# A change to a kernel

A Trainium2 kernel in raw Bass. Each change is traced through the code before it is run; then its result is given, and at the end why.

## The inputs

The reference program's inputs, by name, type and shape:

~~~text
L0_attn_x: float32 [8, 512, 128]
L0_attn_Wq: float32 [128, 128]
L0_attn_bq: float32 [128]
L0_attn_Wk: float32 [128, 128]
L0_attn_bk: float32 [128]
L0_attn_Wv: float32 [128, 128]
L0_attn_bv: float32 [128]
L0_attn_Wo: float32 [128, 128]
L0_attn_bo: float32 [128]
L0_ffn_gate_w: float32 [8, 128]
L0_ffn_gate_b: float32 [8]
L0_ffn_w1: float32 [8, 128, 176]
L0_ffn_b1: float32 [8, 176]
L0_ffn_w3: float32 [8, 128, 176]
L0_ffn_b3: float32 [8, 176]
L0_ffn_w2: float32 [8, 176, 128]
L0_ffn_b2: float32 [8, 128]
L0_ffn_sw1: float32 [128, 176]
L0_ffn_sb1: float32 [176]
L0_ffn_sw3: float32 [128, 176]
L0_ffn_sb3: float32 [176]
L0_ffn_sw2: float32 [176, 128]
L0_ffn_sb2: float32 [128]
L0_c: float32 [8, 128]
L0_wmod: float32 [128, 768]
~~~

## The kernel

This version passes the check below. Parts that the changes do not touch are left out, as marked.

~~~python
from contextlib import ExitStack
import concourse.bass as bass
from concourse import mybir
F32 = mybir.dt.float32
BF16 = mybir.dt.bfloat16
U32 = mybir.dt.uint32
ALU = mybir.AluOpType
ACT = mybir.ActivationFunctionType
AX_X = mybir.AxisListType.X
P = 128
B, N, D = 8, 512, 128
NH, DH, TOP = 16, 8, 32
NQ = N // P
E, HID = 8, 176
FT = -(-(E + 1) * HID // P)
SCALE = DH ** -0.5
# ... lines 17 to 29 stand in the diff
def after(eng, sem, value):
    if isinstance(value, int) and value <= 0:
        return
    eng.wait_ge(sem, value)
def apart(eng, sem, value):
    after(eng, sem, value)
    if not isinstance(value, int):
        eng.nop(nofuse=True)
def build_program(nc, x_d, weights, parts_d, out_d):
    ctx = ExitStack()
    with ctx:
        def sb(name, shape, dt=F32):
            return ctx.enter_context(nc.sbuf_tensor(name, shape, dt))
# ... lines 43 to 46 left out
        W = {}
        for name, ap in weights.items():
# ... lines 49 to 55 stand in the diff
        mod = sb("mod", [P, 6, B])
        g_sign = sb("g_sign", [P, 2, B])
        g_neg = sb("g_neg", [P, 2, B])
# ... lines 59 to 64 stand in the diff
        meanvar = sb("meanvar", [P, 2, NQ, 2])
# ... lines 66 to 70 left out
        xn2 = sb("xn2", [P, NQ, D])
        hT = sb("hT", [P, N])
        KQ = sb("KQ", [P, 2, N])
# ... lines 74 to 89 stand in the diff
        h2T = sb("h2T", [P, N])
        rmax = sb("rmax", [P, NQ])
        rdif = sb("rdif", [P, NQ, E])
        rexp = sb("rexp", [P, NQ, E])
        rs = sb("rs", [P, NQ])
        rinv = sb("rinv", [P, NQ])
        rscore = sb("rscore", [P, NQ, E])
        rbias = sb("rbias", [P, NQ, E])
        rtop = sb("rtop", [P, NQ, 8])
        ridx = sb("ridx", [P, NQ, 8], U32)
        ridf = sb("ridf", [P, NQ, 2])
        rhit = sb("rhit", [P, 2, NQ, E])
# ... lines 102 to 117 left out
        pS = ps("pS", [P, NC_ * 512])
        pT = ps("pT", [P, 512])
        F0 = ps("F0", [P, 512])
# ... lines 121 to 131 stand in the diff
            log_full rsub_done rexp_done route rw_done rwT_full rwT_done
            up1_full up3_full gate_full a_done c_done u_done t_done t1_done r_done v_done h_done w2_done
            y_full z_done zT_full fin_done norm_step sub_step pool_step1_in pool_step1 pool_step2"""
        s = {n: sem("s_" + n) for n in names.split()}
        stacked = [sem(f"s_stacked{hp}") for hp in range(NH // 2)]
# ... lines 137 to 141 left out
        def _(sp):
# ... lines 143 to 151 left out
            def store_parts(bb):
                for hp in range(NH // 2):
                    after(sp, stacked[hp], 64 * bb)
                for side, split in enumerate(("k_split", "q_split")):
                    sp.wait_ge(s[split], bb + 1)
                    for a in range(3):
                        n = min(3, PAIRS - 3 * a)
                        src = PART[:, side, 0:n, :] if side == 0 else \
                            PART[:, side, a:a + 1, :].to_broadcast([P, n, N])
                        sp.dma_start(parts_d[side, 3 * a:3 * a + n, :, :].rearrange("t p n -> p t n"), src)\
                            .then_inc(s["parts_stored"], 16)
# ... lines 163 to 169 stand in the diff
                            sp.dma_start(dst[64 * e:64 * e + 64, hp, :], parts_d[side, :, rows:rows + DH, :])\
                                .then_inc(stacked[hp], 16)
            def batch(b, old, next_x, prep):
# ... lines 173 to 199 left out
            sp.wait_ge(s["stored"], 16 * B)
        n_attn_loads = 16 * (len(weights) - len(ffn_names))
        n_ffn_loads = 16 * len(ffn_names)
# ... lines 203 to 208 stand in the diff
            pool.memset(rw[:, :, E:E + 1], 1.0).then_inc(s["rw_ready"], 1)
            pool.memset(rw[:, :, WHOLE + E:WHOLE + E + 1], 1.0).then_inc(s["rw_ready"], 1)
# ... lines 211 to 216 stand in the diff
                pool.wait_ge(s[step], 3 * bb + 1)
                pool.tensor_tensor(rstd[:, ln, :], veps[:, ln, :], minus_half[:, :], ALU.pow).then_inc(s[step], 1)
                pool.wait_ge(s[step], 3 * bb + 2)
# ... lines 220 to 229 stand in the diff
                pool.wait_ge(s[evac], bb + 1)
                pool.tensor_tensor(KQ[:, side, :], KQ[:, side, :], PART[:, side, 0, :], ALU.subtract)\
                    .then_inc(s["split_step"], 1)
                apart(pool, s["split_step"], at + 1)
                pool.tensor_copy(PART[:, side, 1, :], KQ[:, side, :]).then_inc(s["split_step"], 1)
                pool.wait_ge(s["split_step"], at + 2)
                pool.tensor_tensor(PART[:, side, 2, :], KQ[:, side, :], PART[:, side, 1, :], ALU.subtract)\
                    .then_inc(s[done], 1)
            def split_weights(b):
                whole = rw[:, :, WHOLE:WHOLE + E]
                apart(pool, s["rw_done"], b + 1)
                steps = (lambda: pool.tensor_copy(rhb[:, 0, :, :], whole),
                         lambda: pool.tensor_copy(rw[:, :, 0:E], rhb[:, 0, :, :]),
                         lambda: pool.tensor_tensor(rrem[:, :, :], whole, rhb[:, 0, :, :], ALU.subtract),
                         lambda: pool.tensor_copy(rhb[:, 1, :, :], rrem[:, :, :]),
                         lambda: pool.tensor_copy(rw[:, :, E + 1:2 * E + 1], rhb[:, 1, :, :]),
                         lambda: pool.tensor_tensor(rw[:, :, 2 * E + 2:3 * E + 2], rrem[:, :, :], rhb[:, 1, :, :],
                                                    ALU.subtract))
                for i, step in enumerate(steps):
# ... lines 249 to 259 stand in the diff
                pool.tensor_tensor(fu[:, tp, :], fa[:, tp, :], fc[:, tp, :], ALU.mult).then_inc(s["u_done"], 1)
                apart(pool, s["t_done"], T + 1)
                pool.tensor_scalar(ft1[:, tp, :], ft[:, tp, :], 1.0, 1.0, ALU.add, ALU.mult).then_inc(s["t1_done"], 1)
            def weigh(T, tp):
                pool.wait_ge(s["r_done"], T + 1)
# ... lines 265 to 309 stand in the diff
            weigh(FT * (B - 1), 0)
            with pool.Fori(0, (FT - 1) // 2) as i:
                for j in range(2):
                    T = FT * (B - 1) + 1 + 2 * i + j
                    gate_product(T, 1 - j)
# ... lines 315 to 341 stand in the diff
                for q in range(NQ):
# ... lines 343 to 365 stand in the diff
                dve.tensor_tensor(osum[:, :, :], x2[:, :, :], F1[:, :].rearrange("p (q d) -> p q d", q=NQ),
                                  ALU.add).then_inc(s["fin_done"], 1)
# ... lines 368 to 374 left out
            def logits_minus_max(b):
                logits = F1[:, 0:NQ * E].rearrange("p (q e) -> p q e", q=NQ)
                dve.wait_ge(s["log_full"], b + 1)
                dve.tensor_reduce(rmax[:, :], logits, AX_X, ALU.max).then_inc(s["route"], 1)
                dve.wait_ge(s["route"], ROUTE * b + 1)
                dve.tensor_tensor(rdif[:, :, :], logits, rmax[:, :].unsqueeze(2).to_broadcast([P, NQ, E]),
# ... lines 381 to 451 stand in the diff
            link(dve.tensor_scalar(c_half[:, :], W["cT"][:, :], 0.5, None, ALU.mult))
# ... lines 453 to 469 left out
            with dve.Fori(2, B - 1) as b:
# ... lines 471 to 512 stand in the diff
                    .then_inc(s["a_done"], 1)
            def linear_3(T, t, tp):
                act.wait_ge(s["up3_full"], T + 1)
                act.activation(fc[:, tp, :], F1[:, :], ACT.Identity, bias=W["b3"][:, bass.ds(t, 1)])\
                    .then_inc(s["c_done"], 1)
# ... lines 518 to 557 left out
            def norm_2(b):
                layer_norm(1, x2, xn2, b, "rstd2", "ln2_done")
                act.wait_ge(s["ln2T_full"], b + 1)
                act.activation(h2T[:, :], F0[:, :], ACT.Identity, bias=mod[:, 3, bass.ds(b, 1)],
                               scale=mod[:, 4, bass.ds(b, 1)]).then_inc(s["h2T_done"], 1)
# ... lines 563 to 565 left out
            def route_rows(b):
                act.wait_ge(s["rwT_full"], b + 1)
                act.activation(rwTb[:, :], F0[0:3 * (E + 1), :], ACT.Copy)
                act.activation(rwT[WHOLE:WHOLE + E + 1, :], F0[WHOLE:WHOLE + E + 1, :], ACT.Copy)\
                    .then_inc(s["rwT_done"], 1)
# ... lines 571 to 621 stand in the diff
                    modulate_1(b + 1)
# ... lines 623 to 638 stand in the diff
            act.wait_ge(s["setup_dve"], SETUP_DVE)
            modulate_1(0)
# ... lines 641 to 653 stand in the diff
            router_exp(B - 1)
            linear_maps(FT * (B - 1), 0, 0)
# ... lines 656 to 663 left out
        def _(pe):
            def four_transposes(dst, src):
                for q in range(NQ):
                    ins = pe.transpose(dst[:, P * q:P * q + P], src[:, q, :] if len(src.shape) == 3
# ... lines 668 to 702 stand in the diff
                transposes(1)
                product(0)
                yield
# ... lines 706 to 712 stand in the diff
            def project_kq(bb):
                pe.wait_ge(s["hT_done"], bb + 1)
                pe.matmul(F0[:, :], W["wkT"][:, :], hT[:, :], start=True, stop=True).then_inc(s["k_full"], 1)
                pe.matmul(F1[:, :], W["wqT"][:, :], hT[:, :], start=True, stop=True).then_inc(s["q_full"], 1)
            def project_v(bb):
                for q in range(NQ):
# ... lines 719 to 728 stand in the diff
                four_transposes(F0, yT).then_inc(s["att_full"], 1)
            def norm_2_and_logits(b):
                pe.wait_ge(s["ln2_done"], b + 1)
                four_transposes(F0, xn2).then_inc(s["ln2T_full"], 1)
                pe.wait_ge(s["h2T_done"], b + 1)
                for q in range(NQ):
                    ins = pe.matmul(F1[:, E * q:E * q + E], h2T[:, P * q:P * q + P], W["gwT"][:, :], start=True, stop=True)
# ... lines 736 to 761 left out
            def expert_tile(b, t):
                T = FT * b + t
                pe.wait_ge(s["r_done"], T)
                up1(T, t)
                yield
                pe.wait_ge(s["c_done"], T)
                up3(T, t)
                yield
                down(T - 1, t - 1)
                yield
                weights_of(T, t)
                yield
# ... lines 774 to 782 left out
            def experts_out(b):
# ... lines 784 to 787 left out
                four_transposes(F1, zT).then_inc(s["zT_full"], 1)
            def run(*pieces):
                for _ in zip(*pieces, strict=True):
                    pass
            def batch(b, prep, ffn, old):
# ... lines 793 to 800 stand in the diff
                        scores(b + 1, 0)
                    if ffn:
# ... lines 803 to 806 left out
                    if h == FIRST_FFN_HEAD:
                        if prep:
# ... lines 809 to 811 left out
# ... lines 812 to 824 stand in the diff
                            pe.wait_ge(s["r_done"], FT * (b - 1))
# ... lines 826 to 834 left out
            pe.matmul(F0[:, 6 * B:6 * B + 1], W["woT"][:, :], W["bv"][:, :], start=True, stop=True)\
                .then_inc(s["setup_pe"], 1)
# ... lines 837 to 843 stand in the diff
            pe.wait_ge(s["sel_ready"], 1)
            batch(1, True, True, False)
# ... lines 846 to 852 stand in the diff
# ... lines 853 to 859 left out
def kernel(**inputs):
# ... lines 861 to 875 left out
    for e in range(E + 1):
        sel[e, e * HID:(e + 1) * HID] = 0.5
# ... lines 878 to 884 stand in the diff
        "iota": np.tile(np.arange(E, dtype=np.float32)[None], (P, 1)),
        "w1": hidden(a["L0_ffn_w1"], a["L0_ffn_sw1"]), "w3": hidden(a["L0_ffn_w3"], a["L0_ffn_sw3"]), "w2": w2,
        "b1": hidden_col(a["L0_ffn_b1"], a["L0_ffn_sb1"]), "b3": hidden_col(a["L0_ffn_b3"], a["L0_ffn_sb3"]),
        "b2": np.pad(b2, ((WHOLE, 0), (0, 0))), "sel": np.tile(sel, (3, 1)),
# ... lines 889 to 901 left out
~~~

## The check

Each version is built for the chip and then run in the instruction-level simulator with its race detector on. The run must end, and the outputs must be finite and agree with the reference within bounds. A version can fail by a data race, a semaphore race, a deadlock, NaN or inf, wrong values, a read of memory that it has not written, or a refusal by the build. The simulator fills memory that was never written with NaN and refuses most reads of bytes that still belong to an earlier tile.

## Change 1, to the kernel above

~~~diff
--- before.py
+++ after.py
@@ -17,13 +17,31 @@
 EPS = 1e-5
 MASKED = -1e30
 TAKEN = -1e38
-TILES = ((3, 0), (2, 512), (0, 896), (1, 1024))
-COLS = sum(P * (q + 1) for q, _ in TILES)
-CHUNK_OF = (0, 1, 1, 2)
-CHUNKS = ((0, 512), (512, 1024), (1024, 1280))
+QH, QL = 4, P // 4
+NG = NH // QH
+STEPS = 4
+TILES = tuple((15 - 2 * s, 14 - 2 * s, 2 * s + 1, 2 * s) for s in range(STEPS))
+KEYS = tuple(tuple(QL * (j + 1) for j in step) for step in TILES)
+AT = tuple(tuple(sum(n[:k]) for k in range(4)) for n in KEYS)
+COLS = sum(KEYS[0])
+NC_ = 3
+CHUNK_OF = (0, 1, 2, 2)
+PS_AT = tuple((0, 512, 1024, 1024 + n[2]) for n in KEYS)
+BLOCKS = tuple(tuple(j // 4 + 1 for j in step) for step in TILES)
+BLOCK_AT = tuple(tuple(sum(n[:k]) for k in range(4)) for n in BLOCKS)
+NB = sum(BLOCKS[0])
+BLOCK_CHUNKS = tuple(((0, n[0]), (n[0], n[0] + n[1]), (n[0] + n[1], NB)) for n in BLOCKS)
+SEARCHED = (3, 4, 4, 4)
 PAIRS = 8
-NC_ = len(CHUNKS)
-SEARCH = 2 * 4 * len(TILES)
+ROUNDS = TOP // 8
+def search_count(s, r, replaced, k):
+    n = SEARCHED[s]
+    return (0 if r == 0 else 4 + n + 2 * n * (r - 1)) + ((4 if r == 0 else n) if replaced else 0) + k + 1
+SEARCH = tuple(search_count(s, ROUNDS - 1, True, SEARCHED[s] - 1) for s in range(STEPS))
+def before(counts, G, s):
+    if s < 0:
+        G, s = G - 1, s + STEPS
+    return sum(counts) * G + sum(counts[:s])
 ROUTE = 12
 WHOLE = 32
 FIRST_FFN_HEAD = NH - FT
@@ -49,7 +67,8 @@
             W[name] = sb("w_" + name, list(ap.shape))
         ident = W["ident"]
         identb = sb("identb", [P, P], BF16)
-        cmaskb = sb("cmaskb", [P, P], BF16)
+        rowsb = sb("rowsb", [P, 2], BF16)
+        cmaskb = sb("cmaskb", [P, QL], BF16)
         c_tanh = sb("c_tanh", [P, B])
         c_half = sb("c_half", [P, B])
         c_silu = sb("c_silu", [P, B])
@@ -59,6 +78,7 @@
         bo_all = sb("bo_all", [P, 1])
         ga_bo = sb("ga_bo", [P, B])
         minus_half = sb("minus_half", [P, NQ])
+        minus_one = sb("minus_one", [P, 4 * STEPS])
         xin = sb("xin", [P, NQ, D])
         xres = sb("xres", [P, NQ, D])
         stats = sb("stats", [P, 2, NQ, 6])
@@ -74,16 +94,20 @@
         PART = sb("PART", [P, 2, 3, N], BF16)
         KS = sb("KS", [P, NH // 2, N], BF16)
         QS = sb("QS", [P, NH // 2, N], BF16)
+        QB = sb("QB", [P, 2, 2, N // QL, P], BF16)
         VX = sb("VX", [P, NQ, NH, DH + 1])
         S = sb("S", [P, 2, COLS])
         WORK = sb("WORK", [P, 2, COLS])
-        TOPV = sb("TOPV", [P, 2, NQ, TOP])
-        NMAX = sb("NMAX", [P, 2, NQ])
-        E1 = sb("E1", [P, 2, COLS])
+        TOPV = sb("TOPV", [P, 2, 4, TOP])
+        NMAX = sb("NMAX", [P, 2, 4])
+        E1 = sb("E1", [P, STEPS, NB * P])
         E2 = sb("E2", [P, 2, COLS])
-        PT = sb("PT", [P, COLS])
-        rsum = sb("rsum", [P, NQ, NH])
-        osb = sb("osb", [P, NQ, NH, DH])
+        PT = sb("PT", [P, NB * P])
+        OW = QH * (DH + 1)
+        ORAW = sb("ORAW", [P, 4 * STEPS, OW])
+        rsum = sb("rsum", [P, 4 * STEPS])
+        onorm = sb("onorm", [P, 4 * STEPS, QH, DH])
+        osb = sb("osb", [P, 4 * STEPS, D])
         OT = sb("OT", [P, N])
         yT = sb("yT", [P, N])
         x2 = sb("x2", [P, NQ, D])
@@ -121,11 +145,9 @@
         F1 = ps("F1", [P, 512])
         pY = ps("pY", [P, 512])
         pO = ps("pO", [P, 512])
-        WO = NH * (DH + 1)
-        o_at = {3: pO[:, 0:WO], 2: pO[:, WO:2 * WO], 1: pO[:, 2 * WO:3 * WO], 0: pS[:, COLS:COLS + WO]}
         names = """w_loaded ffn_loaded xin_loaded xres_loaded stored
             const_ready vx_ones rw_ready setup_act setup_dve setup_pe
-            scores scopied nmax_done e1_done e2_done search p_done pt_full pt_evac pv_done
+            scores scopied nmax_done e1_done e2_done search p_done pt_full pt_evac pv_done o_evac zeroed spread
             k_full q_full k_evac q_evac k_split q_split split_step parts_stored rsplit sel_ready v_full v_evac
             bn1 rstd1 ln1_done ln1T_full hT_done
             norm_done OT_full OT_evac wo_full yT_done att_full res_done bn2 rstd2 ln2_done ln2T_full h2T_done
@@ -163,7 +185,7 @@
                 apart(sp, s["parts_stored"], 96 * (bb + 1))
             def load_stacks(bb):
                 for hp in range(NH // 2):
-                    after(sp, s["scores"], NC_ * (NH * (bb - 1) + 2 * hp + 2))
+                    after(sp, s["scores"], NC_ * (NH * (bb - 1) + QH * (hp // 2) + STEPS))
                     for side, dst in enumerate((KS, QS)):
                         for e in range(2):
                             rows = DH * (2 * hp + e)
@@ -203,6 +225,11 @@
         @block.gpsimd
         def _(pool):
             pool.memset(minus_half[:, :], -0.5).then_inc(s["const_ready"], 1)
+            pool.memset(minus_one[:, :], -1.0).then_inc(s["const_ready"], 1)
+            for g in range(2):
+                for p in range(2):
+                    own = QL * 2 * (1 - p)
+                    pool.memset(QB[:, g, p, :, own:own + 2 * QL], 0.0).then_inc(s["const_ready"], 1)
             pool.memset(VX[:, :, :, :], 1.0).then_inc(s["vx_ones"], 1)
             pool.memset(rw[:, :, :], 0.0).then_inc(s["rw_ready"], 1)
             pool.wait_ge(s["rw_ready"], 1)
@@ -211,6 +238,7 @@
             pool.wait_ge(s["w_loaded"], n_attn_loads)
             pool.tensor_copy(identb[:, :], ident[:, :]).then_inc(s["const_ready"], 1)
             pool.tensor_copy(cmaskb[:, :], W["cmask"][:, :]).then_inc(s["const_ready"], 1)
+            pool.tensor_copy(rowsb[:, :], W["rows"][:, :]).then_inc(s["const_ready"], 1)
             def rsqrt(ln, bb, bn, step, done):
                 apart(pool, s[bn], bb + 1)
                 pool.tensor_scalar(veps[:, ln, :], meanvar[:, ln, :, 1], EPS, 1.0, ALU.add, ALU.mult).then_inc(s[step], 1)
@@ -220,10 +248,35 @@
                 pool.tensor_tensor(mrs[:, ln, :], meanvar[:, ln, :, 0], rstd[:, ln, :], ALU.mult).then_inc(s[step], 1)
                 apart(pool, s[step], 3 * bb + 3)
                 pool.tensor_scalar(nmr[:, ln, :], mrs[:, ln, :], -1.0, 1.0, ALU.mult, ALU.mult).then_inc(s[done], 1)
-            def neg_max(H, par):
-                apart(pool, s["search"], SEARCH * H + len(TILES))
-                pool.tensor_scalar(NMAX[:, par, :], TOPV[:, par, :, 0], -SCALE, 1.0, ALU.mult,
+            def neg_max(G, st):
+                apart(pool, s["search"], before(SEARCH, G, st) + search_count(st, 0, False, 3))
+                pool.tensor_scalar(NMAX[:, st % 2, :], TOPV[:, st % 2, :, 0], -SCALE, 1.0, ALU.mult,
                                    ALU.mult).then_inc(s["nmax_done"], 1)
+            def spread(b, g, piece):
+                p, e = piece // 2, piece % 2
+                G = NG * b + g
+                own = QL * (2 * p + e)
+                if e == 0:
+                    pool.wait_ge(stacked[2 * g + p], 64 * (b + 1))
+                after(pool, s["scores"], NC_ * STEPS * (G - 1))
+                pool.tensor_tensor(QB[:, g % 2, p, :, own:own + QL],
+                                   QS[:, 2 * g + p, :].rearrange("r (j c) -> r j c", c=QL),
+                                   rowsb[:, e:e + 1].unsqueeze(2).to_broadcast([P, N // QL, QL]),
+                                   ALU.mult).then_inc(s["spread"], 1)
+            def normalise(b, g):
+                G = NG * b + g
+                pool.wait_ge(s["o_evac"], STEPS * (G + 1))
+                pool.tensor_tensor(rsum[:, :], ORAW[:, :, DH], minus_one[:, :], ALU.pow).then_inc(s["norm_step"], 1)
+                after(pool, s["OT_full"], b)
+                pool.wait_ge(s["norm_step"], 2 * G + 1)
+                pool.tensor_tensor(onorm[:, :, :, :], ORAW[:, :, :].rearrange("p k (e c) -> p k e c", e=QH)[:, :, :, 0:DH],
+                                   rsum[:, :].unsqueeze(2).unsqueeze(3).to_broadcast([P, 4 * STEPS, QH, DH]),
+                                   ALU.mult).then_inc(s["norm_step"], 1)
+                pool.wait_ge(s["norm_step"], 2 * G + 2)
+                pool.tensor_tensor(osb[:, :, QH * DH * g:QH * DH * g + QH * DH],
+                                   onorm[:, :, :, :].rearrange("p k e d -> p k (e d)"),
+                                   W["own"][:, :].unsqueeze(1).to_broadcast([P, 4 * STEPS, QH * DH]),
+                                   ALU.mult).then_inc(s["norm_done"], 1)
             def split(bb, side):
                 evac, done = (("k_evac", "k_split"), ("q_evac", "q_split"))[side]
                 at = 4 * bb + 2 * side
@@ -249,11 +302,11 @@
                     if i:
                         apart(pool, s["rsplit"], len(steps) * b + i)
                     step().then_inc(s["rsplit"], 1)
-            def keep_selected(H, par):
-                for k, (q, at) in enumerate(TILES):
-                    n = P * (q + 1)
-                    pool.wait_ge(s["e2_done"], 4 * H + k + 1)
-                    pool.tensor_tensor(E1[:, par, at:at + n], E1[:, par, at:at + n], E2[:, par, at:at + n],
+            def keep_selected(G, st):
+                for k in range(SEARCHED[st]):
+                    n, at, to = KEYS[st][k], AT[st][k], P * BLOCK_AT[st][k]
+                    pool.wait_ge(s["e2_done"], before(SEARCHED, G, st) + k + 1)
+                    pool.tensor_tensor(E1[:, st, to:to + n], E1[:, st, to:to + n], E2[:, st % 2, at:at + n],
                                        ALU.subtract).then_inc(s["p_done"], 1)
             def gate_product(T, tp):
                 pool.wait_ge(s["c_done"], T + 1)
@@ -265,45 +318,49 @@
                 pool.tensor_tensor(fv[:, tp, :], fu[:, tp, :], fr[:, tp, :], ALU.mult).then_inc(s["v_done"], 1)
                 pool.wait_ge(s["v_done"], T + 1)
                 pool.tensor_tensor(fh[:, tp, :], fv[:, tp, :], ft1[:, tp, :], ALU.mult).then_inc(s["h_done"], 1)
-            def head(b, h, ffn, par):
-                H = NH * b + h
-                neg_max(H, par)
-                if ffn:
-                    T = FT * (b - 1) + h - FIRST_FFN_HEAD
-                    tp = (par + FIRST_FFN_HEAD) % 2
-                    gate_product(T, tp)
-                    weigh(T, tp)
-                keep_selected(H, par)
             def batch(b, prep, ffn):
-                head(b, 0, False, 0)
-                head(b, 1, False, 1)
-                if ffn:
-                    rsqrt(1, b - 1, "bn2", "pool_step2", "rstd2")
-                if prep:
-                    rsqrt(0, b + 1, "bn1", "pool_step1", "rstd1")
-                head(b, 2, False, 0)
-                neg_max(NH * b + 3, 1)
-                if prep:
-                    split(b + 1, 0)
-                    split(b + 1, 1)
-                if ffn:
-                    gate_product(FT * (b - 1), 0)
-                keep_selected(NH * b + 3, 1)
-                if ffn:
-                    split_weights(b - 1)
-                    weigh(FT * (b - 1), 0)
-                with pool.Fori(2, NH // 2) as p:
-                    head(b, 2 * p, ffn, 0)
-                    head(b, 2 * p + 1, ffn, 1)
+                for h in range(NH):
+                    g, st = h // STEPS, h % STEPS
+                    G = NG * b + g
+                    T, tp = FT * (b - 1) + h - FIRST_FFN_HEAD, (h - FIRST_FFN_HEAD) % 2
+                    if ffn and h == 2:
+                        rsqrt(1, b - 1, "bn2", "pool_step2", "rstd2")
+                    if prep and h == 2:
+                        rsqrt(0, b + 1, "bn1", "pool_step1", "rstd1")
+                    neg_max(G, st)
+                    for piece in ((0,), (1, 2), (3,), ())[st]:
+                        if g < NG - 1:
+                            spread(b, g + 1, piece)
+                        elif prep:
+                            spread(b + 1, 0, piece)
+                    if prep and h == FIRST_FFN_HEAD:
+                        split(b + 1, 0)
+                        split(b + 1, 1)
+                    if ffn and h >= FIRST_FFN_HEAD:
+                        gate_product(T, tp)
+                        if h > FIRST_FFN_HEAD:
+                            weigh(T, tp)
+                    if st == 0 and g:
+                        normalise(b, g - 1)
+                    elif st == 0 and ffn:
+                        normalise(b - 1, NG - 1)
+                    keep_selected(G, st)
+                    if ffn and h == FIRST_FFN_HEAD:
+                        split_weights(b - 1)
+                        weigh(T, tp)
             rsqrt(0, 0, "bn1", "pool_step1", "rstd1")
             split(0, 0)
             split(0, 1)
             pool.wait_ge(s["ffn_loaded"], n_ffn_loads)
             pool.tensor_copy(selb[:, :], W["sel"][:, :]).then_inc(s["sel_ready"], 1)
+            pool.wait_ge(s["const_ready"], 9)
+            for piece in range(4):
+                spread(0, 0, piece)
             batch(0, True, False)
             with pool.Fori(1, B - 1) as b:
                 batch(b, True, True)
             batch(B - 1, False, True)
+            normalise(B - 1, NG - 1)
             rsqrt(1, B - 1, "bn2", "pool_step2", "rstd2")
             gate_product(FT * (B - 1), 0)
             split_weights(B - 1)
@@ -315,27 +372,28 @@
                     weigh(T, 1 - j)
         @block.vector
         def _(dve):
-            def head(b, h, par):
-                H = NH * b + h
-                for r in range(TOP // 8):
-                    for k, (q, at) in enumerate(TILES):
-                        n = P * (q + 1)
-                        src = (WORK if r else S)[:, par, at:at + n]
+            def step(b, g, st):
+                G, par, n_search = NG * b + g, st % 2, SEARCHED[st]
+                H = STEPS * G + st
+                start = before(SEARCH, G, st)
+                for r in range(ROUNDS):
+                    src = WORK if r else S
+                    for k in range(n_search if r else 4):
+                        n, at = KEYS[st][k], AT[st][k]
                         if r == 0:
                             if k == 0:
                                 apart(dve, s["nmax_done"], H - 1)
                             apart(dve, s["scopied"], NC_ * H + CHUNK_OF[k] + 1)
                         else:
-                            apart(dve, s["search"], SEARCH * H + 8 * r - 4 + k + 1)
-                        dve.max(TOPV[:, par, q, 8 * r:8 * r + 8], src).then_inc(s["search"], 1)
-                    for k, (q, at) in enumerate(TILES):
-                        n = P * (q + 1)
-                        src = (WORK if r else S)[:, par, at:at + n]
-                        if r == 0:
-                            apart(dve, s["e2_done"], 4 * (H - 2) + k + 1)
-                        apart(dve, s["search"], SEARCH * H + 8 * r + k + 1)
-                        dve.match_replace(out=WORK[:, par, at:at + n], in_to_replace=TOPV[:, par, q, 8 * r:8 * r + 8],
-                                          in_values=src, imm_value=TAKEN).then_inc(s["search"], 1)
+                            apart(dve, s["search"], start + search_count(st, r - 1, True, k))
+                        dve.max(TOPV[:, par, k, 8 * r:8 * r + 8], src[:, par, at:at + n]).then_inc(s["search"], 1)
+                    for k in range(n_search):
+                        n, at = KEYS[st][k], AT[st][k]
+                        if r == 0 and k == 0:
+                            apart(dve, s["e2_done"], before(SEARCHED, G, st - 1))
+                        apart(dve, s["search"], start + search_count(st, r, False, k))
+                        dve.match_replace(out=WORK[:, par, at:at + n], in_to_replace=TOPV[:, par, k, 8 * r:8 * r + 8],
+                                          in_values=src[:, par, at:at + n], imm_value=TAKEN).then_inc(s["search"], 1)
             def statistics(ln, src, bb, step, done):
                 for q in range(NQ):
                     dve.bn_stats(stats[:, ln, q, :], src[:, q, :]).then_inc(s[step], 1)
@@ -343,23 +401,6 @@
                     apart(dve, s[step], 4 * bb + q + 1)
                     last = dve.bn_aggr(meanvar[:, ln, q, :], stats[:, ln, q, :])
                 last.then_inc(s[done], 1)
-            def normalise_heads(b, prev_scores):
-                dve.wait_ge(s["pv_done"], NH * (b + 1))
-                if prev_scores is not None:
-                    dve.wait_ge(s["scopied"], prev_scores)
-                big = pO[:, 0:3 * WO].rearrange("p (q h c) -> p q h c", q=3, c=DH + 1)
-                small = pS[:, COLS:COLS + WO].rearrange("p (h c) -> p h c", c=DH + 1)
-                dve.reciprocal(rsum[:, 1:4, :], big[:, :, :, DH]).then_inc(s["norm_step"], 1)
-                dve.reciprocal(rsum[:, 0, :], small[:, :, DH]).then_inc(s["norm_step"], 1)
-                after(dve, s["OT_full"], b)
-                dve.wait_ge(s["norm_step"], 2 * b + 1)
-                for i, q in enumerate((3, 2, 1)):
-                    dve.tensor_tensor(osb[:, q, :, :], big[:, i, :, 0:DH],
-                                      rsum[:, 1 + i, :].unsqueeze(2).to_broadcast([P, NH, DH]), ALU.mult)
-                dve.wait_ge(s["norm_step"], 2 * b + 2)
-                dve.tensor_tensor(osb[:, 0, :, :], small[:, :, 0:DH],
-                                  rsum[:, 0, :].unsqueeze(2).to_broadcast([P, NH, DH]),
-                                  ALU.mult).then_inc(s["norm_done"], 1)
             def finish(fb):
                 dve.wait_ge(s["zT_full"], fb + 1)
                 after(dve, s["stored"], 16 * fb)
@@ -381,71 +422,70 @@
                                   ALU.subtract).then_inc(s["rsub_done"], 1)
             def routing(b):
                 at = [ROUTE * b + 1]
-                def step(ins):
+                def link_step(ins):
                     ins.then_inc(s["route"], 1)
                     at[0] = at[0] + 1
                 def settle():
                     apart(dve, s["route"], at[0])
                 dve.wait_ge(s["rexp_done"], b + 1)
                 dve.wait_ge(s["ffn_loaded"], n_ffn_loads)
-                step(dve.tensor_reduce(rs[:, :], rexp[:, :, :], AX_X, ALU.add))
+                link_step(dve.tensor_reduce(rs[:, :], rexp[:, :, :], AX_X, ALU.add))
                 settle()
-                step(dve.reciprocal(rinv[:, :], rs[:, :]))
+                link_step(dve.reciprocal(rinv[:, :], rs[:, :]))
                 settle()
-                step(dve.tensor_tensor(rscore[:, :, :], rexp[:, :, :],
+                link_step(dve.tensor_tensor(rscore[:, :, :], rexp[:, :, :],
                                        rinv[:, :].unsqueeze(2).to_broadcast([P, NQ, E]), ALU.mult))
                 settle()
-                step(dve.tensor_tensor(rbias[:, :, :], rscore[:, :, :],
+                link_step(dve.tensor_tensor(rbias[:, :, :], rscore[:, :, :],
                                        W["gb"][:, :].unsqueeze(1).to_broadcast([P, NQ, E]), ALU.add))
                 settle()
                 for q in range(NQ):
                     ins = dve.max(rtop[:, q, :], rbias[:, q, :])
-                step(ins)
+                link_step(ins)
                 settle()
                 for q in range(NQ):
                     ins = dve.max_index(ridx[:, q, :], rtop[:, q, :], rbias[:, q, :])
-                step(ins)
+                link_step(ins)
                 settle()
-                step(dve.tensor_copy(ridf[:, :, :], ridx[:, :, 0:2]))
+                link_step(dve.tensor_copy(ridf[:, :, :], ridx[:, :, 0:2]))
                 settle()
                 for i in range(2):
-                    step(dve.tensor_tensor(rhit[:, i, :, :], ridf[:, :, i:i + 1].to_broadcast([P, NQ, E]),
+                    link_step(dve.tensor_tensor(rhit[:, i, :, :], ridf[:, :, i:i + 1].to_broadcast([P, NQ, E]),
                                            W["iota"][:, :].unsqueeze(1).to_broadcast([P, NQ, E]), ALU.is_equal))
                 settle()
-                step(dve.tensor_tensor(rhit[:, 0, :, :], rhit[:, 0, :, :], rhit[:, 1, :, :], ALU.add))
+                link_step(dve.tensor_tensor(rhit[:, 0, :, :], rhit[:, 0, :, :], rhit[:, 1, :, :], ALU.add))
                 settle()
-                step(dve.tensor_tensor(rdif[:, :, :], rhit[:, 0, :, :], rscore[:, :, :], ALU.mult))
+                link_step(dve.tensor_tensor(rdif[:, :, :], rhit[:, 0, :, :], rscore[:, :, :], ALU.mult))
                 settle()
                 after(dve, s["rwT_full"], b)
                 if not isinstance(b, int) or b == 0:
                     dve.wait_ge(s["rw_ready"], 3)
                 dve.tensor_copy(rw[:, :, WHOLE:WHOLE + E], rdif[:, :, :]).then_inc(s["rw_done"], 1)
             def batch(b, prep, ffn, old):
-                head(b, 0, 0)
+                step(b, 0, 0)
                 if old:
                     finish(b - 2)
-                if ffn:
-                    normalise_heads(b - 1, NC_ * (NH * b + 1) + NC_)
-                head(b, 1, 1)
+                step(b, 0, 1)
                 if ffn:
                     residual(b - 1)
                 if prep:
                     dve.wait_ge(s["xin_loaded"], 16 * (b + 2))
                     statistics(0, xin, b + 1, "pool_step1_in", "bn1")
-                head(b, 2, 0)
+                step(b, 0, 2)
                 if ffn:
                     logits_minus_max(b - 1)
-                head(b, 3, 1)
+                step(b, 0, 3)
                 if ffn:
                     routing(b - 1)
-                with dve.Fori(2, NH // 2) as p:
-                    head(b, 2 * p, 0)
-                    head(b, 2 * p + 1, 1)
+                with dve.Fori(1, NG) as g:
+                    for st in range(STEPS):
+                        step(b, g, st)
             at = [0]
             def link(ins):
                 at[0] += 1
                 ins.then_inc(s["setup_dve"], 1)
                 dve.wait_ge(s["setup_dve"], at[0])
+            dve.memset(E1[:, :, :], 0.0).then_inc(s["zeroed"], 1)
             dve.wait_ge(s["xin_loaded"], 16)
             statistics(0, xin, 0, "pool_step1_in", "bn1")
             dve.wait_ge(s["setup_act"], 1)
@@ -471,42 +511,58 @@
                 batch(b, True, True, True)
             batch(B - 1, False, True, True)
             finish(B - 2)
-            normalise_heads(B - 1, None)
             residual(B - 1)
             logits_minus_max(B - 1)
             routing(B - 1)
             finish(B - 1)
         @block.scalar
         def _(act):
-            def copy_scores(H, par):
-                for i, (lo, hi) in enumerate(CHUNKS):
+            def copy_scores(G, st):
+                if st == STEPS:
+                    G, st = G + 1, 0
+                H, par = STEPS * G + st, st % 2
+                for i in range(NC_):
                     act.wait_ge(s["scores"], NC_ * H + i + 1)
                     if i == 0:
-                        after(act, s["search"], SEARCH * (H - 2) + 8)
+                        back = (st - 2) % STEPS
+                        after(act, s["search"], before(SEARCH, G, st - 2) + search_count(back, 0, True, SEARCHED[back] - 1))
                         after(act, s["e1_done"], 4 * (H - 1))
-                    act.activation(S[:, par, lo:hi], pS[:, lo:hi], ACT.Copy).then_inc(s["scopied"], 1)
-            def exp_all(H, par):
+                    at, n = AT[st][i], COLS - AT[st][i] if i == 2 else KEYS[st][i]
+                    act.activation(S[:, par, at:at + n], pS[:, 512 * i:512 * i + n], ACT.Copy).then_inc(s["scopied"], 1)
+            def exp_all(G, st):
+                H, par = STEPS * G + st, st % 2
                 act.wait_ge(s["nmax_done"], H + 1)
-                after(act, s["pt_full"], NC_ * (H - 1))
-                for k, (q, at) in enumerate(TILES):
-                    n = P * (q + 1)
-                    act.activation(E1[:, par, at:at + n], S[:, par, at:at + n], ACT.Exp,
-                                   bias=NMAX[:, par, q:q + 1], scale=SCALE).then_inc(s["e1_done"], 1)
-            def exp_rest(H, par):
-                for k, (q, at) in enumerate(TILES):
-                    n = P * (q + 1)
-                    act.wait_ge(s["search"], SEARCH * H + SEARCH - 4 + k + 1)
+                after(act, s["pt_full"], NC_ * (H - 3))
+                for k in range(4):
+                    n, at, to = KEYS[st][k], AT[st][k], P * BLOCK_AT[st][k]
+                    act.activation(E1[:, st, to:to + n], S[:, par, at:at + n], ACT.Exp,
+                                   bias=NMAX[:, par, k:k + 1], scale=SCALE).then_inc(s["e1_done"], 1)
+            def exp_rest(G, st):
+                par = st % 2
+                for k in range(SEARCHED[st]):
+                    n, at = KEYS[st][k], AT[st][k]
+                    act.wait_ge(s["search"], before(SEARCH, G, st) + search_count(st, ROUNDS - 1, True, k))
                     act.activation(E2[:, par, at:at + n], WORK[:, par, at:at + n], ACT.Exp,
-                                   bias=NMAX[:, par, q:q + 1], scale=SCALE).then_inc(s["e2_done"], 1)
-            def evacuate_chunk(H, i):
-                lo, hi = CHUNKS[i]
+                                   bias=NMAX[:, par, k:k + 1], scale=SCALE).then_inc(s["e2_done"], 1)
+            def evacuate_chunk(G, st, i):
+                if st < 0:
+                    G, st = G - 1, st + STEPS
+                H = STEPS * G + st
+                lo, hi = (P * n for n in BLOCK_CHUNKS[st][i])
                 act.wait_ge(s["pt_full"], NC_ * H + i + 1)
                 if i == 0:
                     after(act, s["pv_done"], H)
                 act.activation(PT[:, lo:hi], pT[:, 0:hi - lo], ACT.Copy).then_inc(s["pt_evac"], 1)
-            def evacuate_probs(H):
+            def evacuate_outputs(G, st):
+                if st < 0:
+                    G, st = G - 1, st + STEPS
+                act.wait_ge(s["pv_done"], STEPS * G + st + 1)
+                after(act, s["norm_done"], G)
+                act.activation(ORAW[:, 4 * st:4 * st + 4, :], pO[:, 0:4 * OW].rearrange("p (k c) -> p k c", k=4),
+                               ACT.Copy).then_inc(s["o_evac"], 1)
+            def evacuate_probs(G, st):
                 for i in range(NC_):
-                    evacuate_chunk(H, i)
+                    evacuate_chunk(G, st, i)
             def linear_1(T, t, tp):
                 act.wait_ge(s["up1_full"], T + 1)
                 act.activation(fa[:, tp, :], F0[:, :], ACT.Identity, bias=W["b1"][:, bass.ds(t, 1)])\
@@ -571,51 +627,56 @@
             def gate_experts(b):
                 act.wait_ge(s["y_full"], b + 1)
                 act.activation(zT[:, :], pY[:, :], ACT.Copy, scale=mod[:, 5, bass.ds(b, 1)]).then_inc(s["z_done"], 1)
-            def head(b, h, ffn, par, more=True):
-                H = NH * b + h
+            def step(b, g, st, ffn, more=True):
+                G = NG * b + g
                 if more:
-                    copy_scores(H + 1, 1 - par)
-                if ffn:
-                    T = FT * (b - 1) + h - FIRST_FFN_HEAD
-                    tp = (par + FIRST_FFN_HEAD) % 2
-                    linear_1(T, h - FIRST_FFN_HEAD, tp)
-                    evacuate_chunk(H - 1, 0)
-                    linear_3(T, h - FIRST_FFN_HEAD, tp)
-                    exp_all(H, par)
-                    evacuate_chunk(H - 1, 1)
+                    copy_scores(G, st + 1)
+                if ffn:
+                    t = STEPS * g + st - FIRST_FFN_HEAD
+                    T, tp = FT * (b - 1) + t, (st + 1) % 2
+                    linear_1(T, t, tp)
+                    evacuate_chunk(G, st - 1, 0)
+                    linear_3(T, t, tp)
+                    exp_all(G, st)
+                    evacuate_chunk(G, st - 1, 1)
                     half_tanh(T, tp)
-                    evacuate_chunk(H - 1, 2)
+                    evacuate_chunk(G, st - 1, 2)
                     expert_weights(T, tp)
                 else:
-                    exp_all(H, par)
-                    evacuate_probs(H - 1)
-                exp_rest(H, par)
+                    exp_all(G, st)
+                    evacuate_probs(G, st - 1)
+                evacuate_outputs(G, st - 1)
+                exp_rest(G, st)
             def batch(b, prep, ffn, old):
-                H = NH * b
-                copy_scores(H + 1, 1)
-                exp_all(H, 0)
-                if ffn:
-                    evacuate_probs(H - 1)
+                G = NG * b
+                copy_scores(G, 1)
+                exp_all(G, 0)
+                if ffn:
+                    evacuate_probs(G, -1)
                 evacuate_v(b)
+                if ffn:
+                    evacuate_outputs(G, -1)
                 if old:
                     gate_experts(b - 2)
-                exp_rest(H, 0)
-                copy_scores(H + 2, 0)
-                exp_all(H + 1, 1)
+                exp_rest(G, 0)
+                copy_scores(G, 2)
+                exp_all(G, 1)
                 if ffn:
                     attention_out(b - 1)
-                evacuate_probs(H)
-                exp_rest(H + 1, 1)
-                copy_scores(H + 3, 1)
-                exp_all(H + 2, 0)
+                evacuate_probs(G, 0)
+                evacuate_outputs(G, 0)
+                exp_rest(G, 1)
+                copy_scores(G, 3)
+                exp_all(G, 2)
                 if ffn:
                     norm_2(b - 1)
                 if prep:
                     layer_norm(0, xin, xn1, b + 1, "rstd1", "ln1_done")
-                evacuate_probs(H + 1)
-                exp_rest(H + 2, 0)
-                copy_scores(H + 4, 0)
-                exp_all(H + 3, 1)
+                evacuate_probs(G, 1)
+                evacuate_outputs(G, 1)
+                exp_rest(G, 2)
+                copy_scores(G, 4)
+                exp_all(G, 3)
                 if ffn:
                     router_exp(b - 1)
                 if prep:
@@ -623,16 +684,17 @@
                     evacuate_kq(b + 1)
                 if ffn:
                     linear_maps(FT * (b - 1), 0, 0)
-                evacuate_probs(H + 2)
-                exp_rest(H + 3, 1)
+                evacuate_probs(G, 2)
+                evacuate_outputs(G, 2)
+                exp_rest(G, 3)
                 if ffn:
                     route_rows(b - 1)
                     expert_weights(FT * (b - 1), 0)
-                with act.Fori(2, NH // 2 - 1) as p:
-                    head(b, 2 * p, ffn, 0)
-                    head(b, 2 * p + 1, ffn, 1)
-                head(b, NH - 2, ffn, 0)
-                head(b, NH - 1, ffn, 1, more=prep)
+                with act.Fori(1, NG - 1) as g:
+                    for st in range(STEPS):
+                        step(b, g, st, ffn)
+                for st in range(STEPS):
+                    step(b, NG - 1, st, ffn, more=prep or st < STEPS - 1)
             act.wait_ge(s["w_loaded"], n_attn_loads)
             act.activation(c_tanh[:, :], W["cT"][:, :], ACT.Tanh, scale=0.5).then_inc(s["setup_act"], 1)
             layer_norm(0, xin, xn1, 0, "rstd1", "ln1_done")
@@ -641,13 +703,15 @@
             evacuate_kq(0)
             copy_scores(0, 0)
             act.wait_ge(s["vx_ones"], 1)
+            act.wait_ge(s["zeroed"], 1)
             act.wait_ge(s["ffn_loaded"], n_ffn_loads)
             batch(0, True, False, False)
             batch(1, True, True, False)
             with act.Fori(2, B - 1) as b:
                 batch(b, True, True, True)
             batch(B - 1, False, True, True)
-            evacuate_probs(NH * B - 1)
+            evacuate_probs(NG * B, -1)
+            evacuate_outputs(NG * B, -1)
             gate_experts(B - 2)
             attention_out(B - 1)
             norm_2(B - 1)
@@ -668,35 +732,45 @@
                                        else src[:, P * q:P * q + P], ident[:, :])
                 return ins
             def scores(b, h):
-                H = NH * b + h
-                rows = slice(64 * (h % 2), 64 * (h % 2) + 64)
-                if h % 2 == 0:
-                    pe.wait_ge(stacked[h // 2], 64 * (b + 1))
-                for k, (q, at) in enumerate(TILES):
-                    n = P * (q + 1)
+                g, st = h // STEPS, h % STEPS
+                G = NG * b + g
+                H = STEPS * G + st
+                if st == 0:
+                    for p in range(2):
+                        pe.wait_ge(stacked[2 * g + p], 64 * (b + 1))
+                    pe.wait_ge(s["spread"], 4 * (G + 1))
+                for k, j in enumerate(TILES[st]):
+                    n, at = KEYS[st][k], PS_AT[st][k]
+                    if k < 3:
+                        after(pe, s["scopied"], NC_ * (H - 1) + CHUNK_OF[k] + 1)
+                    for p in range(2):
+                        pe.matmul(pS[:, at:at + n], QB[:, g % 2, p, j, :], KS[:, 2 * g + p, 0:n],
+                                  start=p == 0, stop=False)
+                    ins = pe.matmul(pS[:, at + n - QL:at + n], identb[:, :], cmaskb[:, :], start=False, stop=True)
                     if k != 2:
-                        after(pe, s["scopied"], NC_ * (H - 1) + CHUNK_OF[k] + 1)
-                    pe.matmul(pS[:, at:at + n], QS[rows, h // 2, P * q:P * q + P], KS[rows, h // 2, 0:n], start=True, stop=False)
-                    ins = pe.matmul(pS[:, at + n - P:at + n], identb[:, :], cmaskb[:, :], start=False, stop=True)
-                    if k != 1:
                         ins.then_inc(s["scores"], 1)
-            def values(b, h, next_copied):
-                H = NH * b + h
-                par = h % 2
+            def values(b, h):
+                g, st = h // STEPS, h % STEPS
+                G = NG * b + g
+                H = STEPS * G + st
                 def transposes(i):
-                    lo, hi = CHUNKS[i]
-                    pe.wait_ge(s["p_done"], 4 * H + (1, 3, 4)[i])
+                    lo, hi = BLOCK_CHUNKS[st][i]
+                    pe.wait_ge(s["p_done"], before(SEARCHED, G, st) + (1, 2, SEARCHED[st])[i])
+                    if i == 2 and SEARCHED[st] == 3:
+                        pe.wait_ge(s["e1_done"], 4 * (H + 1))
                     after(pe, s["pt_evac"], NC_ * H + i)
-                    for c in range(lo, hi, P):
-                        ins = pe.transpose(pT[:, c - lo:c - lo + P], E1[:, par, c:c + P], ident[:, :])
+                    for c in range(lo, hi):
+                        ins = pe.transpose(pT[:, P * (c - lo):P * (c - lo) + P], E1[:, st, P * c:P * c + P], ident[:, :])
                     ins.then_inc(s["pt_full"], 1)
                 def product(k):
-                    q, at = TILES[k]
                     pe.wait_ge(s["pt_evac"], NC_ * H + CHUNK_OF[k] + 1)
-                    pe.wait_ge(s["v_evac"], b + 1)
-                    for kb in range(q + 1):
-                        ins = pe.matmul(o_at[q][:, h * (DH + 1):(h + 1) * (DH + 1)], PT[:, at + P * kb:at + P * kb + P],
-                                        VX[:, kb, h, :], start=kb == 0, stop=kb == q)
+                    if k == 0:
+                        pe.wait_ge(s["v_evac"], b + 1)
+                        after(pe, s["o_evac"], H)
+                    for kb in range(BLOCKS[st][k]):
+                        at = P * (BLOCK_AT[st][k] + kb)
+                        ins = pe.matmul(pO[:, OW * k:OW * k + OW], PT[:, at:at + P], VX[:, kb, QH * g:QH * g + QH, :],
+                                        start=kb == 0, stop=kb == BLOCKS[st][k] - 1)
                     return ins
                 transposes(0)
                 yield
@@ -706,7 +780,6 @@
                 transposes(2)
                 product(1)
                 yield
-                pe.wait_ge(s["scopied"], next_copied)
                 product(2)
                 product(3).then_inc(s["pv_done"], 1)
                 yield
@@ -719,10 +792,14 @@
                     ins = pe.matmul(F0[:, P * q:P * q + P], hT[:, P * q:P * q + P], W["wvT"][:, :], start=True, stop=True)
                 ins.then_inc(s["v_full"], 1)
             def attention_out(b):
-                pe.wait_ge(s["norm_done"], b + 1)
+                pe.wait_ge(s["norm_done"], NG * (b + 1))
                 if not (isinstance(b, int) and b == B - 1):
                     pe.wait_ge(s["v_evac"], b + 2)
-                four_transposes(F0, osb[:, :, :, :].rearrange("p q h d -> p q (h d)")).then_inc(s["OT_full"], 1)
+                for slot, j in enumerate(j for step in TILES for j in step):
+                    ins = pe.matmul(F0[:, QL * j:QL * j + QL], osb[:, slot, :],
+                                    W["ident32"][:, :], start=True, stop=True)
+                ins.then_inc(s["OT_full"], 1)
+                after(pe, s["fin_done"], b)
                 pe.wait_ge(s["OT_evac"], b + 1)
                 pe.matmul(F1[:, :], W["woT"][:, :], OT[:, :], start=True, stop=True).then_inc(s["wo_full"], 1)
                 pe.wait_ge(s["yT_done"], b + 1)
@@ -793,8 +870,6 @@
                 for h in range(NH):
                     H = NH * b + h
                     last = h == NH - 1
-                    if ffn and h == 1:
-                        pe.wait_ge(s["norm_done"], b)
                     if not last:
                         scores(b, h + 1)
                     elif prep:
@@ -812,13 +887,12 @@
                             project_kq(b + 1)
                         if ffn:
                             first_tile(b - 1, prep)
-                    copied = NC_ * (H + 2) if prep or not last else NC_ * (H + 1)
                     if h > FIRST_FFN_HEAD and ffn:
-                        run(expert_tile(b - 1, h - FIRST_FFN_HEAD), values(b, h - 1, copied))
+                        run(expert_tile(b - 1, h - FIRST_FFN_HEAD), values(b, h - 1))
                     elif h:
-                        run(values(b, h - 1, copied))
+                        run(values(b, h - 1))
                     elif ffn:
-                        run(values(b - 1, NH - 1, copied))
+                        run(values(b - 1, NH - 1))
                     if h == 0:
                         pe.wait_ge(s["k_evac"], b + 1)
                         if old:
@@ -837,7 +911,7 @@
             norm_1(0)
             pe.wait_ge(s["setup_dve"], SETUP_DVE)
             project_kq(0)
-            pe.wait_ge(s["const_ready"], 3)
+            pe.wait_ge(s["const_ready"], 9)
             scores(0, 0)
             batch(0, True, False, False)
             pe.wait_ge(s["ffn_loaded"], n_ffn_loads)
@@ -846,7 +920,7 @@
             with pe.Fori(2, B - 1) as b:
                 batch(b, True, True, True)
             batch(B - 1, False, True, True)
-            run(values(B - 1, NH - 1, NC_ * NH * B))
+            run(values(B - 1, NH - 1))
             experts_out(B - 2)
             attention_out(B - 1)
             norm_2_and_logits(B - 1)
@@ -878,7 +952,9 @@
     b2 = np.concatenate([a["L0_ffn_b2"], a["L0_ffn_sb2"][None]], 0)
     w = {
         "cT": a["L0_c"].T, "wmod": a["L0_wmod"], "ident": np.eye(P, dtype=np.float32),
-        "cmask": np.triu(np.full((P, P), MASKED, np.float32), 1),
+        "cmask": np.tile(np.triu(np.full((QL, QL), MASKED, np.float32), 1), (QH, 1)),
+        "rows": np.repeat(np.eye(2, dtype=np.float32), P // 2, 0), "own": np.kron(np.eye(QH), np.ones((QL, DH))).astype(np.float32),
+        "ident32": np.tile(np.eye(QL, dtype=np.float32), (QH, 1)),
         "wqT": a["L0_attn_Wq"].T, "wkT": a["L0_attn_Wk"].T, "wvT": a["L0_attn_Wv"].T, "woT": a["L0_attn_Wo"].T,
         "bq": col(a["L0_attn_bq"]), "bk": col(a["L0_attn_bk"]), "bv": col(a["L0_attn_bv"]), "bo": col(a["L0_attn_bo"]),
         "gwT": a["L0_ffn_gate_w"].T, "gb": np.tile(a["L0_ffn_gate_b"][None], (P, 1)),
~~~

### Trace

1. Hunks in order.
- Constants: `TILES` becomes 4 steps of 4 query tiles of `QL` = 32; new `KEYS`, `AT`, `PS_AT`, `BLOCKS`, `SEARCHED`, `search_count`, `before`.
- SBUF: `rowsb`, `minus_one`, `QB`, `ORAW`, `onorm` added; `cmaskb`, `E1`, `rsum`, `osb` reshaped; `TOPV`, `NMAX`, `PT` rewritten at the same shapes; `S`, `WORK`, `E2` shrink with `COLS`.
- `o_at` removed; semaphores `o_evac`, `zeroed`, `spread` added.
- SP: `load_stacks` waits on another `scores` count.
- Pool: memsets of `minus_one`, `QB`; copy of `rowsb`; new `spread`, `normalise`; `batch` unrolled.
- DVE: `head` becomes `step`; `normalise_heads` removed; memset of `E1`.
- ACT: (G, st) indexing; new `evacuate_outputs` from `pO` to `ORAW`.
- PE: `scores` reads `QB`; `values` writes `pO[:, OW*k:...]`; `attention_out` uses matmuls with `ident32` and a `fin_done` wait; `norm_done` and `next_copied` waits removed; `const_ready` 9.
- Host: `cmask`, `rows`, `own`, `ident32`.

2. Numbers. `KEYS[0]` = (512, 480, 64, 32), `KEYS[3]` = (320, 288, 256, 224), sum 1088 in every step. `BLOCKS` = (4,4,1,1), (4,4,1,1), (3,3,2,2), (3,3,2,2); NB = 10; each chunk is at most 4 blocks and fits `pT`. The last `pS` tile ends at 1024+256+224 = 1504, inside bank 2. `OW` = 36, so 4·36 = 144 columns of `pO`. `SEARCH` = (4+3+12+3+3 = 25, 32, 32, 32), equal to the DVE increments: step 0 issues 4+3+6+6+6 = 25.

3. Do the Pool operands fit the engine? `spread`, `normalise` and the memsets touch only SBUF, and no pattern has more than three free dims. `const_ready`: 1+1+4+1+1+1 = 9, the waited value. The SBUF total cannot be formed, since lines 43-46, 66-70 and 102-117 are left out.

4. Is `QB` ordered? `spread` for group G writes `QB[:, g % 2]` after `scores >= 12*(G-1)`, the end of group G-2, its last reader; PE waits `spread >= 4*(G+1)`. For G = 1, pieces 0, 1-2, 3 go out at h = 0, 1, 2, reaching 8 before `scores(0, 4)`. Columns outside pair p are zeroed at set-up, and `rowsb` zeroes the other head's 64 rows.

5. `KS`/`QS` reload. For bb = 1, hp = 0 the wait is 3·(0+0+4) = 12, all scores of group 0; hp = 7 gives 3·16 = 48. Pool's reads of `QS` precede those scores through the `spread` wait. In the other direction `spread(b+1, 0, ·)` waits `stacked >= 64*(b+2)`, whose stores need `split(b+1)`, issued at h = 3, before h = 12.

6. Search and `E1`. Rewriting `TOPV` at step H waits `nmax_done >= H-1`; rewriting `WORK` waits `e2_done >= before(SEARCHED, G, st-1)`, the end of step H-2. `exp_all` waits `pt_full >= 3*(H-3)`, the end of step H-4, which used the same `st`. Block padding in `E1` (tile 480 in 512 columns) comes from the DVE memset, waited by `zeroed`, and is never rewritten because each `st` keeps its layout. The unsearched tile of 32 keys is guarded by `e1_done >= 4*(H+1)`. ACT overwriting `NMAX`'s readers: `neg_max` at H follows `keep_selected` at H-1 and H-2, which waited `e2_done` of those steps.

7. Is `E2` rewritten before Pool has read it? `exp_rest` at H writes `E2[:, par]`, read by `keep_selected` at H-2. Earlier on ACT, `exp_all` waited `nmax_done >= H+1`, and `evacuate_chunk(H-1, 2)` waited `pt_full`, which needs `p_done` of all of step H-1, counted after step H-2. That chain orders it.

8. `pO` and `ORAW`. `product(0)` waits `o_evac >= H`; `evacuate_outputs` waits `pv_done >= H+1`. `start=True` on k+1 clears the bank's bits only after group k has finished. `ORAW` for group G is overwritten after `norm_done >= G`, which the third op of `normalise(G-1)` raises, behind `norm_step >= 2G`. In `pS` bank 2, tile 2's mask matmul precedes tile 3's `start`, as the Trainium skill, PSUM page, requires for two groups that both use `start` in the same bank and quadrant.

9. Is there a cycle? Pool at h = 4 runs `gate_product`, `weigh`, then `normalise(b, 0)`, waiting `o_evac >= 4(G+1)`: ACT's `evacuate_outputs` of step 3, inside ACT step 4, after `expert_weights`. That needs `values(b, 3)` on PE at h = 4, which waits on Pool only for `keep_selected` of step 3, already issued. `weights_of` there needs nothing later on Pool in the printed lines; `up1`, `down`, `weights_of` are left out. At h = 0, `normalise(b-1, 3)` needs `evacuate_outputs(G, -1)`, behind `evacuate_v(b)`; PE issues `values(b-1, 15)` and then the h = 0 work without a `norm_done` wait. The counts close at the tail too: `o_evac` reaches 128, `norm_done` 32.

10. Are the values in `ORAW` usable? Row (e, c) holds head e's probabilities times `VX` of four heads. The ones column at `DH` is the same sum for every head, so `ORAW[:, :, DH]` is the row sum, positive. `own` keeps block e; the matmul with `ident32` sums over e and yields `F0[d, 32j + c]`, the transposed layout. Tiles with fewer than 32 unmasked keys replace `MASKED` entries, whose exp is 0.

11. `normalise` chain. `rsum` is written by op 1 of group G and read by op 2 of group G-1. Op 3 of G-1 waited `norm_step >= 2G`, on the same engine, before op 1 of G is issued, so that read has completed. `onorm` written by op 2 of G, read by op 3 of G-1: op 1 of G waits `o_evac >= 4(G+1)`, raised by ACT after `norm_done >= G`, which closes it. `osb` is rewritten after `OT_full >= b`.

12. Removed `normalise_heads` took its waits on `pv_done`, `scopied` and `OT_full` with it. On DVE, `finish(b-2)` reads `F1`, then PE's `woT` matmul of `attention_out(b-1)` writes `F1`; the old order ran through `norm_done`. The new `after(pe, s["fin_done"], b)` with argument b-1 needs b-1 finishes, and `finish(b-2)` is number b-1. `F0` is still guarded by `v_evac >= b+2`. `residual` and its waits are left out.

13. Consecutive register waits. `spread` issues `wait_ge(stacked)` and `after(scores)` on different semaphores inside `Fori`; each counter has one incrementing engine except `const_ready`, all Pool, waited at its full 9, and `stacked`, waited at multiples of 64 with the next load held by step 5.

14. Weighing. No printed line leaves an access unordered, no wait count is out of reach, and the arithmetic follows the layout. Open are the SBUF total, the size of the unrolled Pool loop, and the left-out FFN pieces. The riskiest new access is ACT's overwrite of `ORAW` against Pool's `normalise`, closed by `after(act, s["norm_done"], G)`; next is `F1`, closed by the `fin_done` wait. The forecast is a pass.

Verdict before the run: it passes the check (chance of passing: 62 in 100).

### Result

The version passed the check.

## Why change 1 passed

A near version failed with a data race:

~~~text
RaceCondition: Serialization hazard (Pool instruction with Q7 core 4 reading SBUF partitions 64-79 then Pool instruction with Q7 core 0 reading SBUF partitions 64-79): the earlier instruction is Pool instruction #35 and engine Pool is only synchronized with Pool instructions through #30 when the current instruction issues; two Q7 cores both reading, or both writing, the same 16 SBUF partitions at the same time can corrupt data and hang the Pool engine (seen on trn2 hardware). Make the Pool engine wait for the earlier instruction's completion before it issues the current one.
Earlier instruction:
[cut]
~~~

From that version to this one (the hunks that bear on the fault; 5 others are left out):

~~~diff
--- before.py
+++ after.py
@@ -68,4 +68,5 @@
         ident = W["ident"]
         identb = sb("identb", [P, P], BF16)
+        rowsb = sb("rowsb", [P, 2], BF16)
         cmaskb = sb("cmaskb", [P, QL], BF16)
         c_tanh = sb("c_tanh", [P, B])
@@ -106,5 +107,6 @@
         ORAW = sb("ORAW", [P, 4 * STEPS, OW])
         rsum = sb("rsum", [P, 4 * STEPS])
-        osb = sb("osb", [P, 4 * STEPS, NH, DH])
+        onorm = sb("onorm", [P, 4 * STEPS, QH, DH])
+        osb = sb("osb", [P, 4 * STEPS, D])
         OT = sb("OT", [P, N])
         yT = sb("yT", [P, N])
@@ -234,4 +239,5 @@
             pool.tensor_copy(identb[:, :], ident[:, :]).then_inc(s["const_ready"], 1)
             pool.tensor_copy(cmaskb[:, :], W["cmask"][:, :]).then_inc(s["const_ready"], 1)
+            pool.tensor_copy(rowsb[:, :], W["rows"][:, :]).then_inc(s["const_ready"], 1)
             def rsqrt(ln, bb, bn, step, done):
                 apart(pool, s[bn], bb + 1)
@@ -250,11 +256,12 @@
                 p, e = piece // 2, piece % 2
                 G = NG * b + g
+                own = QL * (2 * p + e)
                 if e == 0:
                     pool.wait_ge(stacked[2 * g + p], 64 * (b + 1))
-                apart(pool, s["scores"], NC_ * STEPS * (G - 1)) if not isinstance(G, int) or G > 1 else None
-                rows = slice(64 * e, 64 * e + 64)
-                own = QL * (2 * p + e)
-                pool.tensor_copy(QB[rows, g % 2, p, :, own:own + QL],
-                                 QS[rows, 2 * g + p, :].rearrange("r (j c) -> r j c", c=QL)).then_inc(s["spread"], 1)
+                after(pool, s["scores"], NC_ * STEPS * (G - 1))
+                pool.tensor_tensor(QB[:, g % 2, p, :, own:own + QL],
+                                   QS[:, 2 * g + p, :].rearrange("r (j c) -> r j c", c=QL),
+                                   rowsb[:, e:e + 1].unsqueeze(2).to_broadcast([P, N // QL, QL]),
+                                   ALU.mult).then_inc(s["spread"], 1)
             def normalise(b, g):
                 G = NG * b + g
@@ -262,10 +269,13 @@
                 pool.tensor_tensor(rsum[:, :], ORAW[:, :, DH], minus_one[:, :], ALU.pow).then_inc(s["norm_step"], 1)
                 after(pool, s["OT_full"], b)
-                pool.wait_ge(s["norm_step"], G + 1)
-                for e in range(QH):
-                    rows = slice(QL * e, QL * e + QL)
-                    ins = pool.tensor_tensor(osb[rows, :, QH * g + e, :], ORAW[rows, :, (DH + 1) * e:(DH + 1) * e + DH],
-                                             rsum[rows, :].unsqueeze(2).to_broadcast([QL, 4 * STEPS, DH]), ALU.mult)
-                ins.then_inc(s["norm_done"], 1)
+                pool.wait_ge(s["norm_step"], 2 * G + 1)
+                pool.tensor_tensor(onorm[:, :, :, :], ORAW[:, :, :].rearrange("p k (e c) -> p k e c", e=QH)[:, :, :, 0:DH],
+                                   rsum[:, :].unsqueeze(2).unsqueeze(3).to_broadcast([P, 4 * STEPS, QH, DH]),
+                                   ALU.mult).then_inc(s["norm_step"], 1)
+                pool.wait_ge(s["norm_step"], 2 * G + 2)
+                pool.tensor_tensor(osb[:, :, QH * DH * g:QH * DH * g + QH * DH],
+                                   onorm[:, :, :, :].rearrange("p k e d -> p k (e d)"),
+                                   W["own"][:, :].unsqueeze(1).to_broadcast([P, 4 * STEPS, QH * DH]),
+                                   ALU.mult).then_inc(s["norm_done"], 1)
             def split(bb, side):
                 evac, done = (("k_evac", "k_split"), ("q_evac", "q_split"))[side]
@@ -344,4 +354,5 @@
             pool.wait_ge(s["ffn_loaded"], n_ffn_loads)
             pool.tensor_copy(selb[:, :], W["sel"][:, :]).then_inc(s["sel_ready"], 1)
+            pool.wait_ge(s["const_ready"], 9)
             for piece in range(4):
                 spread(0, 0, piece)
@@ -944,4 +954,5 @@
         "cT": a["L0_c"].T, "wmod": a["L0_wmod"], "ident": np.eye(P, dtype=np.float32),
         "cmask": np.tile(np.triu(np.full((QL, QL), MASKED, np.float32), 1), (QH, 1)),
+        "rows": np.repeat(np.eye(2, dtype=np.float32), P // 2, 0), "own": np.kron(np.eye(QH), np.ones((QL, DH))).astype(np.float32),
         "ident32": np.tile(np.eye(QL, dtype=np.float32), (QH, 1)),
         "wqT": a["L0_attn_Wq"].T, "wkT": a["L0_attn_Wk"].T, "wvT": a["L0_attn_Wv"].T, "woT": a["L0_attn_Wo"].T,
~~~

The exposed place is Pool's handling of head rows in `spread` and `normalise`. The near version sliced partitions: `rows = slice(64 * e, 64 * e + 64)` in `spread`, `rows = slice(QL * e, QL * e + QL)` in `normalise`. In a Pool compute instruction the Q7 cores count from the operand's start partition. With e = 1, `QS[rows, 2 * g + p, :]` starts at 64, so core 0 reads partitions 64-79, while an earlier instruction starting at partition 0 has core 4 there. That matches the message. It names only #35 and #30. Of the printed lines only the e = 1 copy, which waits on no Pool instruction, fits as the later instruction, behind an earlier full-width Pool read. The e = 2 slice of `normalise` does not fit: it follows `pool.wait_ge(s["norm_step"], G + 1)`, and only slices of rows 0 to 63 stand between that wait and it. The rule comes from the message: two cores reading the same 16 partitions at once need a completion wait.

This version starts every printed Pool operand at partition 0: `spread` multiplies `QS[:, 2 * g + p, :]` by `rowsb[:, e:e + 1]`, and `normalise` masks with `W["own"]`. Each core stays on its own partitions. The new read of `rowsb` is ordered by `pool.wait_ge(s["const_ready"], 9)`, counting 1+1+4+1+1+1. No chip run was made.

The trace in hindsight. No step reached the deciding fact: step 3 checked Pool operands for memory and dims, never their start partition, and step 4 took `rowsb` only as arithmetic. The semaphore counts of steps 2 to 8, 11 and 12 recount correctly and closed the other risks. Step 10 is false in its last sentence: only tile j = 0 has rows with fewer than 32 unmasked keys, and with `SEARCHED[0]` = 3 that tile never reaches `match_replace`. Step 6 names ACT as overwriting where `NMAX` is written by Pool's `neg_max` and read by ACT, and step 13 lists `const_ready` as an exception although Pool alone raises it. None of these bore on the verdict. Step 9 rested on the left-out `up1`, `down` and `weights_of`, step 12 on the left-out `residual`. The result settles the doubts over SBUF space, the unrolled Pool loop and a cycle through the FFN pieces, for the build and the simulator.

To carry over. When a change adds Pool compute instructions, check the start partition of each operand: a slice such as rows 64 to 127 shifts which Q7 core serves those partitions, so after an earlier Pool instruction in which a different core also reads, or also writes, the same partitions it needs a completion wait or an explicit drain, or else a full-width form with a mask.
